# A change to a kernel

A Trainium2 kernel in Tile for eight cores. Each change is traced through the code before it is run; then its result is given, and at the end why.

## The inputs

From the reference program:

~~~python
kernel_name = 'mk_sandwich_d1_jaxref_r4_0dc602'
_drawn_inputs = setup_float32
def setup_float32(seed: int=0):
    np.random.seed(seed)
    _w = jnp.asarray
    def _L0_attn_setup():
        import jax, jax.numpy as jnp
        import numpy as np
        D_MODEL = 256
        NUM_HEADS = 16
        D_K = D_MODEL // NUM_HEADS
        B, S = (4, 512)
        key = jax.random.key(0)
        k1, k2, k3 = jax.random.split(key, 3)
        x = jax.random.normal(k1, (B, S, D_MODEL), dtype=jnp.float32)
        w_qkv = jax.random.normal(k2, (3, NUM_HEADS, D_K, D_MODEL), dtype=jnp.float32) / np.sqrt(D_MODEL)
        w_o = jax.random.normal(k3, (D_MODEL, D_MODEL), dtype=jnp.float32) / np.sqrt(D_MODEL)
        return {'x': x, 'w_qkv': w_qkv, 'w_o': w_o}
    _L0_attn_in = _L0_attn_setup()
    def _L0_ffn_setup():
        import jax, jax.numpy as jnp
        import numpy as np
        D_MODEL, D_FF, RANK = (256, 1024, 64)
        B, S = (4, 1024)
        key = jax.random.key(0)
        ks = jax.random.split(key, 7)
        return {'x': jax.random.normal(ks[0], (B, S, D_MODEL), dtype=jnp.float32), 'U1': jax.random.normal(ks[1], (D_MODEL, RANK), dtype=jnp.float32) * 0.02, 'V1': jax.random.normal(ks[2], (RANK, D_FF), dtype=jnp.float32) * 0.02, 'b1': jnp.zeros((D_FF,), dtype=jnp.float32), 'U2': jax.random.normal(ks[3], (D_FF, RANK), dtype=jnp.float32) * 0.02, 'V2': jax.random.normal(ks[4], (RANK, D_MODEL), dtype=jnp.float32) * 0.02, 'b2': jnp.zeros((D_MODEL,), dtype=jnp.float32)}
    _L0_ffn_in = _L0_ffn_setup()
    _d = {'L0_attn_x': _L0_attn_in['x'], 'L0_attn_w_qkv': _L0_attn_in['w_qkv'], 'L0_attn_w_o': _L0_attn_in['w_o'], 'L0_ffn_U1': _L0_ffn_in['U1'], 'L0_ffn_V1': _L0_ffn_in['V1'], 'L0_ffn_b1': _L0_ffn_in['b1'], 'L0_ffn_U2': _L0_ffn_in['U2'], 'L0_ffn_V2': _L0_ffn_in['V2'], 'L0_ffn_b2': _L0_ffn_in['b2']}
    _x0 = _d['L0_attn_x']
    _d['L0_attn_x'] = jax.random.normal(jax.random.fold_in(jax.random.key(0), 1), (8, 1024, 256), dtype=_x0.dtype)
    del _x0
    return _d
def setup_float32(seed=0):
    import zlib
    import numpy as np
    out = dict(_drawn_inputs(seed))
    spreads = {'L0_ffn_b1': (0.0, 0.1), 'L0_ffn_b2': (0.0, 0.1)}
    factors = {'L0_ffn_U1': 3.59, 'L0_ffn_V1': 3.605}
    for name, (base, spread) in spreads.items():
        noise = np.random.default_rng([zlib.crc32(name.encode()), seed]).standard_normal(out[name].shape)
        drawn = base * np.exp(spread * noise) if base else spread * noise
        out[name] = jnp.asarray(drawn.astype(out[name].dtype))
    for name, factor in factors.items():
        out[name] = (out[name] * factor).astype(out[name].dtype)
    return out
def setup_inputs():
    return {k: jnp.asarray(v).astype(jnp.bfloat16) for k, v in setup_float32(0).items()}
~~~

## The kernel

This version passes the check below.

~~~python
from contextlib import ExitStack
from concourse import mybir
from concourse.libnrt import ArmIdentity
from concourse.kernels.custom_comms.operand import get_peer_info
import concourse.bass as bass
from concourse.masks import make_identity
FP = mybir.dt.float32
BF = mybir.dt.bfloat16
AF = mybir.ActivationFunctionType
ALU = mybir.AluOpType
AX = mybir.AxisListType
EPS = 1e-5
SAFE = 4 * 70.0
NCH = 4
ON_ACT = 2
ENG = [mybir.EngineType.PE, mybir.EngineType.Activation, mybir.EngineType.DVE, mybir.EngineType.Pool]
CW = 256
def input_shard_spec():
    return {"L0_attn_x": (("core_a", "core_b", "hbm"), None, None)}
def kernel(tc, ins, outs):
    nc = tc.nc
    out = outs[0]
    x_d = ins["L0_attn_x"][0].rearrange("(c t p) m -> c p t m", c=NCH, p=128)
    wqkv_d = ins["L0_attn_w_qkv"].rearrange("q h k m -> (q h k) m").rearrange("(r p) m -> p r m", p=128)
    with tc.sbuf_pool(name="const", bufs=1) as cp, \
         tc.sbuf_pool(name="work", bufs=2) as wp, \
         tc.sbuf_pool(name="ptp", bufs=8) as ptp, tc.sbuf_pool(name="gsp", bufs=3) as gp_, \
         tc.psum_pool(name="psp", bufs=1) as psp:
        def bank(b, n=1, dt=FP):
            t = psp.tile([128, 512 * n], FP, name=f"bank{b}_{n}", offset=2048 * b)
            return t[:] if dt == FP else t[:].bitcast(dt)
        pair_n = [0]
        def pair():
            pair_n[0] += 1
            return 2 * ((pair_n[0] - 1) % 3)
        def ms(dt=FP):
            return bank(7, 1, dt)
        xs = [cp.tile([128, 2, 256], BF, name=f"x{c}") for c in range(NCH)]
        wq_sb = cp.tile([128, 6, 256], BF, name="wq_sb")
        wo_sb = cp.tile([128, 2, 256], BF, name="wo_sb")
        u1 = cp.tile([128, 2, 64], BF, name="u1")
        v1 = cp.tile([128, 1024], BF, name="v1")
        u2 = cp.tile([128, 8, 64], BF, name="u2")
        v2 = cp.tile([128, 256], BF, name="v2")
        v2c = cp.tile([128, 1, 256], BF, name="v2c")
        nc.sync.dma_start(out=xs[0][:], in_=x_d[0])
        nc.gpsimd.memset(v1[64:128, :], 0.0)
        nc.gpsimd.memset(v2[64:128, :], 0.0)
        nc.scalar.dma_start(out=wq_sb[:], in_=wqkv_d)
        for c in range(1, NCH):
            nc.sync.dma_start(out=xs[c][:], in_=x_d[c])
        nc.sync.dma_start(out=wo_sb[:], in_=ins["L0_attn_w_o"].rearrange("(r p) d -> p r d", p=128))
        nc.sync.dma_start(out=u1[:], in_=ins["L0_ffn_U1"].rearrange("(c p) r -> p c r", p=128))
        nc.sync.dma_start(out=v1[0:64, :], in_=ins["L0_ffn_V1"][:, :])
        nc.sync.dma_start(out=v1[64:65, :], in_=ins["L0_ffn_b1"][:].unsqueeze(0))
        nc.sync.dma_start(out=u2[:], in_=ins["L0_ffn_U2"].rearrange("(c p) r -> p c r", p=128))
        nc.sync.dma_start(out=v2[0:64, :], in_=ins["L0_ffn_V2"][:, :])
        nc.sync.dma_start(out=v2[64:65, :], in_=ins["L0_ffn_b2"][:].unsqueeze(0))
        warm = cp.tile([128, 512], BF, name="warm")
        ident = cp.tile([128, 128], BF, name="ident")
        nhalf = cp.tile([128, 2], FP, name="nhalf")
        par = cp.tile([128, 2], FP, name="par")
        ind = cp.tile([128, 8], FP, name="ind")
        indb = cp.tile([128, 8], BF, name="indb")
        sq = cp.tile([128, NCH, 2, 2, 64], BF, name="sq")
        big = cp.tile([8, NCH, 2, 2], FP, name="big")
        flag = cp.tile([1, 1], mybir.dt.int32, name="flag")
        wT = cp.tile([128, 3, 2, 256], BF, name="wT")
        woT = cp.tile([128, 2, 256], BF, name="woT")
        va = cp.tile([128, 8, 16, 17], BF, name="va")
        xT = [cp.tile([128, 2, CW], BF, name=f"xT{c}") for c in range(NCH)]
        qs = [cp.tile([128, 2, CW], BF, name=f"qs{c}") for c in range(NCH)]
        qp2 = [cp.tile([128, 2, 8, CW], BF, name=f"qp{c}") for c in range(2)]
        qp = [qp2[c % 2] for c in range(NCH)]
        kT = [cp.tile([128, 2, CW], BF, name=f"kT{c}") for c in range(NCH)]
        x1 = [cp.tile([128, 2, 256], FP, name=f"x1_{c}") for c in range(NCH)]
        res = [cp.tile([128, 256], BF, name=f"res{i}") for i in range(8)]
        pT1 = [cp.tile([128, CW], BF, name=f"pT1_{c}") for c in range(5)]
        ones8 = cp.tile([8, 128], FP, name="ones8")
        qf = [cp.tile([128, 128], BF, name=f"qf{i}") for i in range(8)]
        every = [cp.tile([128, 8, 256], BF, name=f"ev{i}") for i in range(8)]
        def stats(src, tag, split=False):
            k = len(src)
            st = wp.tile([128, 2, 6], FP, name="st" + tag)
            mv = wp.tile([128, 2, 2], FP, name="mv" + tag)
            rs = wp.tile([128, 2], FP, name="rs" + tag)
            for t in range(k):
                nc.vector.bn_stats(st[:, t, :], src[t])
            def rest():
                for t in range(k):
                    nc.vector.bn_aggr(mv[:, t, :], st[:, t, :])
                ve = wp.tile([128, 2], FP, name="ve" + tag)
                nc.vector.tensor_scalar(ve[:, 0:k], mv[:, 0:k, 1], EPS, None, op0=ALU.add)
                nc.gpsimd.tensor_tensor(rs[:, 0:k], ve[:, 0:k], nhalf[:, 0:k], op=ALU.pow)
                return mv, rs
            return rest if split else rest()
        def ln_T(src, dst, tag, split=False):
            k = len(src)
            if split:
                rest = stats(src, tag, True)
                yield -1
                mv, rs = rest()
            else:
                mv, rs = stats(src, tag)
            yield -2 if tag == "a" else -3
            xn = wp.tile([128, 2, 256], BF, name="xn" + tag)
            for t in range(k):
                nc.vector.tensor_scalar(xn[:, t, :], src[t], mv[:, t, 0:1], rs[:, t:t + 1],
                                        op0=ALU.subtract, op1=ALU.mult)
            yield 1 if tag == "a" else 2
            to_T([xn[:, t, :] for t in range(k)], dst)
            yield 2
        def to_T(src, dst):
            k = len(src)
            ps = ms(BF)[:, 0:256 * k].rearrange("p (a q) -> p a q", a=2)
            for mc in range(2):
                for t in range(k):
                    nc.tensor.transpose(ps[:, mc, t * 128:(t + 1) * 128], src[t][:, mc * 128:(mc + 1) * 128], ident[:])
            nc.vector.tensor_copy(dst, ps)
        def wtrans(i):
            ps = bank((0, 1, 6)[i], 1, BF)
            for r in range(2):
                for mc in range(2):
                    nc.tensor.transpose(ps[:, mc * 256 + r * 128:mc * 256 + r * 128 + 128],
                                        wq_sb[:, 2 * i + r, mc * 128:(mc + 1) * 128], ident[:])
            dst = wT[:, i, :, :].rearrange("p c d -> p (c d)")
            return lambda: nc.scalar.copy(dst, ps[:, 0:512])
        def pad_op(eng, c, s_, b, T):
            eng.tensor_scalar(qp[c][32 * s_:32 * s_ + 32, T, 2 * s_ + b, :], qs[c][32 * s_:32 * s_ + 32, T, :],
                              par[32 * s_:32 * s_ + 32, b:b + 1], None, op0=ALU.mult)
        def qk_mm(c, qk, T, dst):
            for mc in range(2):
                nc.tensor.matmul(dst, lhsT=wT[:, qk, mc, T * 128:(T + 1) * 128], rhs=xT[c][:, mc, :], start=(mc == 0), stop=(mc == 1))
        def prep0():
            src = [xs[0][:, t, :] for t in range(2)]
            mv, rs = stats(src, "z")
            yield
            xn = wp.tile([128, 2, 256], BF, name="xnz")
            for t in range(2):
                nc.vector.tensor_scalar(xn[:, t, :], src[t], mv[:, t, 0:1], rs[:, t:t + 1], op0=ALU.subtract, op1=ALU.mult)
            yield
            to_T([xn[:, t, :] for t in range(2)], xT[0][:])
            yield
            q0, k0, q1, k1 = [bank(b)[:, 0:256] for b in (4, 5, 2, 3)]
            qk_mm(0, 0, 0, q0)
            qk_mm(0, 1, 0, k0)
            qk_mm(0, 0, 1, q1)
            qk_mm(0, 1, 1, k1)
            nc.vector.tensor_copy(qs[0][:, 0, :], q0)
            nc.scalar.copy(kT[0][:, 0, :], k0)
            for j in range(8):
                if j < 6:
                    pad_op(nc.vector, 0, j // 2, j % 2, 0)
                else:
                    nc.scalar.activation(qp[0][96:128, 0, j, :], q0[96:128, :], AF.Copy, scale=par[96:128, j % 2:j % 2 + 1])
            nc.scalar.copy(kT[0][:, 1, :], k1)
            nc.vector.tensor_copy(qs[0][:, 1, :], q1)
            yield
            for j in range(8):
                pad_op(nc.vector, 0, j // 2, j % 2, 1)
                if j == 2:
                    yield
            yield
        def v_gen(c):
            ps = ms().rearrange("p (t d) -> p t d", t=2)
            for t in range(2):
                for mc in range(2):
                    nc.tensor.matmul(ps[:, t, :], lhsT=xT[c][:, mc, t * 128:(t + 1) * 128], rhs=wT[:, 2, mc, :],
                                     start=(mc == 0), stop=(mc == 1))
            nc.vector.tensor_copy(va[:, 2 * c:2 * c + 2, :, 0:16], ps.rearrange("p t (h d) -> p t h d", d=16))
            msf[0] = now[0] + 2
            yield 2
        def prep(c):
            yield from ln_T([xs[c][:, t, :] for t in range(2)], xT[c], "a", c == 1)
            if c == 1:
                pb = pair()
            for qk, dst in enumerate((qs[c], kT[c])):
                ps = (bank(pb + qk) if c == 1 else ms()).rearrange("p (t q) -> p t q", t=2)
                for T in range(2):
                    qk_mm(c, qk, T, ps[:, T, :])
                if c == 1 and qk == 1:
                    yield -1
                    nc.scalar.copy(dst[:], ps)
                else:
                    nc.vector.tensor_copy(dst[:], ps)
                if c > 1:
                    msf[0] = now[0] + 2
                    if qk == 0:
                        while now[0] + 2 < last_S[2 * c - 3]:
                            yield -1
                        for h in range(8):
                            nc.sync.dma_start(out=qp[c][16 * h:16 * h + 16, :, h, :], in_=qs[c][16 * h:16 * h + 16, :, :])
                    yield 2 if qk == 0 else -1
                else:
                    yield -1
            nm.append(norms(c))
            if c == 1:
                for s_ in range(4):
                    for b in range(2):
                        pad_op(nc.vector, c, s_, b, slice(0, 2))
            ve[c] = add(v_gen(c), 4 - now[0] if c == 1 else 2, True)
            yield 1
        def norms(c):
            f0 = wp.tile([128, 2, 2, 256], BF, name="f0")
            f1 = wp.tile([128, 2, 2, 128], BF, name="f1")
            for j, t in enumerate((qs[c], kT[c])):
                nc.vector.tensor_tensor(f0[:, j, :, :], t[:], t[:], op=ALU.mult)
                yield
            nc.vector.tensor_tensor(f1[:], f0[:, :, :, 0:128], f0[:, :, :, 128:256], op=ALU.max)
            yield
            nc.vector.tensor_tensor(sq[:, c, :, :, :], f1[:, :, :, 0:64], f1[:, :, :, 64:128], op=ALU.max)
            yield
        def head_norms(g):
            yield 0
            ps = ms()[0:8, :].rearrange("p (c j t q) -> p c j t q", c=2, j=2, t=2)
            nc.tensor.matmul(ps, lhsT=indb[:], rhs=sq[:, 2 * g:2 * g + 2, :, :, :], start=True, stop=True)
            nc.vector.tensor_reduce(big[:, 2 * g:2 * g + 2, :, :], ps, op=ALU.max, axis=AX.X)
            msf[0] = now[0] + 2
            yield 1
        def guard():
            pr = wp.tile([8, NCH, 2], FP, name="pr")
            pm = wp.tile([8, 1], FP, name="pm")
            for c in range(1, NCH):
                nc.vector.tensor_tensor(big[:, c, 1, :], big[:, c, 1, :], big[:, c - 1, 1, :], op=ALU.max)
            nc.vector.tensor_tensor(pr[:], big[:, :, 0, :], big[:, :, 1, :], op=ALU.mult)
            nc.vector.tensor_reduce(pm[:], pr[:], op=ALU.max, axis=AX.XY)
            nc.vector.tensor_scalar(pm[:], pm[:], SAFE * SAFE, None, op0=ALU.is_gt)
            yield 3
            ps = ms()[0:1, 0:1]
            nc.tensor.matmul(ps, lhsT=pm[:], rhs=ones8[:, 0:1], start=True, stop=True)
            nc.vector.tensor_scalar(flag[:], ps, 0.5, None, op0=ALU.is_gt)
            yield 2
        def exact():
            i32 = 128 * 15
            low = cp.tile([128, i32], BF, name="low")
            lowT = cp.tile([128, i32], BF, name="lowT")
            identf = cp.tile([128, 128], FP, name="identf")
            qsA = cp.tile([128, 16, 128], BF, name="qsA")
            kA = cp.tile([128, 2048], BF, name="kA")
            vA = cp.tile([128, 2176], BF, name="vA")
            avA = cp.tile([128, 8, 17], FP, name="avA")
            xA = cp.tile([128, 8, 256], BF, name="xA")
            x1A = cp.tile([128, 8, 256], FP, name="x1A")
            atA = cp.tile([128, 16, 128], BF, name="atA")
            pA = cp.tile([64, 8, 128], BF, name="pA")
            q8 = cp.tile([128, 8, 128], BF, name="q8")
            mx = cp.tile([128, 8], FP, name="mx")
            mp = cp.tile([8, 8, 128], FP, name="mp")
            rc8 = cp.tile([128, 8], FP, name="rc8")
            ptx = cp.tile([128, 8, 128], BF, name="ptx")
            aTx = cp.tile([128, 2, 128], BF, name="aTx")
            xnx = cp.tile([128, 256], BF, name="xnx")
            nc.gpsimd.memset(low[:], 0.0)
            nc.gpsimd.affine_select(out=lowT[:], in_=low[:], pattern=[[1, i32]], base=-896, channel_multiplier=-1,
                                    compare_op=ALU.is_ge, fill=-1e30)
            nc.gpsimd.affine_select(out=low[:], in_=low[:], pattern=[[-1, i32]], base=896, channel_multiplier=1,
                                    compare_op=ALU.is_ge, fill=-1e30)
            make_identity(nc, identf[:])
            for c in range(NCH):
                nc.scalar.copy(qsA[:, 4 * c:4 * c + 4, :].rearrange("p (t h) q -> p h t q", h=2),
                               qs[c][:].rearrange("p h (t q) -> p h t q", t=2))
                nc.scalar.copy(kA[:].rearrange("p (t k) -> p t k", t=2)[:, :, CW * c:CW * c + CW], kT[c][:])
                nc.scalar.copy(xA[:, 2 * c:2 * c + 2, :], xs[c][:])
            for T in range(2):
                nc.scalar.copy(vA[:, 1088 * T:1088 * T + 1088].rearrange("p (k d) -> p k d", k=8), va[:, :, 8 * T:8 * T + 8, :].rearrange("p k h d -> p k (h d)"))
            with tc.For_i(0, 16, hint_engines=()) as u:
                T = u % 2
                i = u // 2
                nc.vector.tensor_tensor(q8[:], qsA[:, bass.ds(u, 1), :].to_broadcast([128, 8, 128]),
                                        ind[:].unsqueeze(2).to_broadcast([128, 8, 128]), op=ALU.mult)
                for h in range(8):
                    sc = bank(hp[2], 2)
                    for b in range(2):
                        nc.tensor.matmul(sc[:, 512 * b:512 * b + 512], lhsT=q8[:, h, :],
                                         rhs=kA[:, bass.ds(T * 1024 + 512 * b, 512)], start=True, stop=True)
                    nc.vector.tensor_tensor(sc, sc, low[:, bass.ds(896 - 128 * i, 1024)], op=ALU.add)
                    nc.vector.tensor_reduce(mx[:, h:h + 1], sc, op=ALU.max, axis=AX.X, negate=True)
                mps = ms()[0:8, 0:128]
                nc.tensor.transpose(mps, mx[:], identf[:])
                nc.vector.tensor_tensor(mp[:], mps.unsqueeze(1).to_broadcast([8, 8, 128]),
                                        identf[0:8, 0:8].unsqueeze(2).to_broadcast([8, 8, 128]), op=ALU.mult)
                nc.vector.memset(avA[:], 0.0)
                with tc.For_i(0, 8, hint_engines=()) as kb:
                    av = bank(6)[:, 0:136].rearrange("p (h d) -> p h d", d=17)
                    sc = bank(hp[2], 2).rearrange("p (h q) -> p h q", h=8)
                    for b in range(2):
                        nc.tensor.matmul(sc[:, 4 * b:4 * b + 4, :], lhsT=kA[:, bass.ds(T * 1024 + kb * 128, 128)],
                                         rhs=q8[:, 4 * b:4 * b + 4, :], start=True, stop=False)
                        nc.tensor.matmul(sc[:, 4 * b:4 * b + 4, :], lhsT=ones8[:], rhs=mp[:, 4 * b:4 * b + 4, :], start=False, stop=True)
                    nc.vector.tensor_tensor(sc, sc, lowT[:, bass.ds(896 - 128 * kb + 128 * i, 128)].unsqueeze(1).to_broadcast([128, 8, 128]), op=ALU.add)
                    nc.scalar.activation(ptx[:], sc, AF.Exp, scale=0.25)
                    for hh in range(8):
                        nc.tensor.matmul(av[:, hh, :], lhsT=ptx[:, hh, :], rhs=vA[:, bass.ds(T * 1088 + kb * 136 + 17 * hh, 17)],
                                         start=(hh == 0), stop=True, skip_group_check=True)
                    nc.vector.tensor_tensor(avA[:], avA[:], av, op=ALU.add)
                nc.vector.reciprocal(rc8[:], avA[:, :, 16])
                nc.vector.tensor_tensor(atA[:, bass.ds(u, 1), :].rearrange("p a (h d) -> p (a h) d", d=16), avA[:, :, 0:16],
                                        rc8[:].unsqueeze(2).to_broadcast([128, 8, 16]), op=ALU.mult)
            nc.scalar.copy(st_at[4][:, 0, :], atA[:, 14:16, :].rearrange("p a q -> p (a q)"))
            with tc.For_i(0, 7, hint_engines=()) as i:
                def turn(src):
                    ps = ms(BF)[:, 0:256].rearrange("p (a q) -> p a q", a=2)
                    for mc in range(2):
                        nc.tensor.transpose(ps[:, mc, :], src(mc), ident[:])
                    nc.vector.tensor_copy(aTx[:], ps)
                turn(lambda mc: atA[:, bass.ds(2 * i + mc, 1), :].rearrange("p a q -> p (a q)"))
                ps = ms()[:, 0:256]
                for dc in range(2):
                    nc.tensor.matmul(ps, lhsT=aTx[:, dc, :], rhs=woT[:, dc, :], start=(dc == 0), stop=(dc == 1))
                moments(ps, "x")
                power("x")
                x1r = x1A[:, bass.ds(i, 1), :].rearrange("p a m -> p (a m)")
                nc.vector.scalar_tensor_tensor(x1r, ps, rst["x"][:, 0:1], xA[:, bass.ds(i, 1), :].rearrange("p a m -> p (a m)"),
                                               op0=ALU.mult, op1=ALU.add)
                moments(x1r, "y")
                power("y")
                nc.vector.tensor_scalar(xnx[:], x1r, mst["y"][:, 0:1], rst["y"][:, 0:1], op0=ALU.subtract, op1=ALU.mult)
                turn(lambda mc: xnx[:, mc * 128:(mc + 1) * 128])
                pp = ms()[0:64, 0:128]
                for mc in range(2):
                    nc.tensor.matmul(pp, lhsT=u1[:, mc, :], rhs=aTx[:, mc, :], start=(mc == 0), stop=(mc == 1))
                nc.vector.tensor_copy(pA[:, bass.ds(i, 1), :].rearrange("p a q -> p (a q)"), pp)
            for i in range(7):
                nc.scalar.copy(x1[i // 2][:, i % 2, :], x1A[:, i, :])
                p = piece_of[i]
                o = 128 * pieces[p].index(i)
                nc.scalar.copy(pT1[p][0:64, o:o + 128], pA[:, i, :])
            for i in range(2):
                H(i, fst[i])
        def normalise(i, av):
            p = piece_of[i]
            t = pieces[p].index(i)
            rc = wp.tile([128, 16], FP, name="rc")
            nc.vector.reciprocal(rc[:], av[:, :, 16])
            nc.vector.tensor_tensor(st_at[p][:, t, :].rearrange("p (h d) -> p h d", d=16), av[:, :, 0:16],
                                    rc[:].unsqueeze(2).to_broadcast([128, 16, 16]), op=ALU.mult)
        def wo_prep():
            ps = ms(BF)[:, 0:512].rearrange("p (a b) -> p a b", a=2)
            for r in range(2):
                for dc in range(2):
                    nc.tensor.transpose(ps[:, dc, r * 128:(r + 1) * 128], wo_sb[:, r, dc * 128:(dc + 1) * 128], ident[:])
            centre(woT, ps, 128, 2)
            yield 2
        def centre(dst, src, p, k):
            st = wp.tile([128, 2, 6], FP, name="stw")
            mv = wp.tile([128, 2, 2], FP, name="mvw")
            for j in range(k):
                nc.vector.bn_stats(st[0:p, j, :], src[:, j, :])
            for j in range(k):
                nc.vector.bn_aggr(mv[0:p, j, :], st[0:p, j, :])
            for j in range(k):
                nc.vector.tensor_scalar(dst[:, j, :], src[:, j, :], mv[0:p, j, 0:1], None, op0=ALU.subtract)
        def v2_prep():
            centre(v2c, v2[:].unsqueeze(1), 128, 1)
            yield 1
        units = [(0, 0, 0), (1, 0, 1), (1, 0, 0), (0, 1, 0), (1, 1, 1), (1, 1, 0)]
        for i in range(2, 8):
            units += [(i, 0, i), (i, 1, i)] + [(i, T, kb) for T in range(2) for kb in range(i)]
        N = len(units)
        a_order = [0, 3, 1, 2, 4, 5]
        for i in range(2, 8):
            u = [n for n in range(N) if units[n][0] == i]
            a_order += [u[0], u[2], u[1]] + u[3:]
        first_of, last_of, last_S = {}, {}, {}
        for n in a_order:
            first_of.setdefault(units[n][0], n)
            last_of[units[n][0]] = n
            last_S[units[n][0]] = max(n, last_S.get(units[n][0], 0))
        pieces = [(0, 1), (2, 3), (4, 5), (6,), (7,)]
        piece_of = {i: k for k, p in enumerate(pieces) for i in p}
        st_sc, st_pt, st_av, st_at = {}, {}, {}, {}
        def S(n):
            i, T, kb = units[n]
            sc = bank(pair(), 2).rearrange("p (h q) -> p h q", h=8)
            st_sc[n] = sc
            kk = kT[kb // 2][:, T, (kb % 2) * 128:(kb % 2) * 128 + 128]
            for b in range(2):
                nc.tensor.matmul(sc[:, 4 * b:4 * b + 4, :], lhsT=kk, rhs=qp[i // 2][:, T, 4 * b:4 * b + 4, (i % 2) * 128:(i % 2) * 128 + 128],
                                 start=True, stop=True)
        def E(n):
            i, T, kb = units[n]
            sc = st_sc.pop(n)
            pt = ptp.tile([128, 8, 128], BF, name="pt")
            st_pt[n] = pt
            nc.scalar.activation(pt[:], sc, AF.Exp, scale=0.25)
            if kb == i:
                nc.gpsimd.affine_select(out=pt[:], in_=pt[:], pattern=[[0, 8], [1, 128]],
                                        base=0, channel_multiplier=-1, compare_op=ALU.is_ge, fill=0.0)
        def A(n):
            i, T, kb = units[n]
            pt = st_pt.pop(n)
            first, last = n == first_of[i], n == last_of[i]
            if first:
                st_av[i] = bank(6)[:, 0:272].rearrange("p (h d) -> p h d", d=17)
            av = st_av[i]
            for hh in range(8):
                nc.tensor.matmul(av[:, T * 8 + hh, :], lhsT=pt[:, hh, :], rhs=va[:, kb, T * 8 + hh, :],
                                 start=(first and hh == 0), stop=last, skip_group_check=True)
            if last:
                p = piece_of[i]
                t = pieces[p].index(i)
                if t == 0:
                    st_at[p] = cp.tile([128, 2, 256], BF, name=f"at{p}")
                normalise(i, av)
                if t == len(pieces[p]) - 1:
                    if p < 4:
                        add(post(p), max(2, 23 - now[0]))
                    else:
                        nc.gpsimd.memset(pT1[p][64:128, 0:128], 1.0)
                        nc.gpsimd.memset(qf[7][64:128, :], 1.0)
        def tok(tile_list, p):
            return [tile_list[i // 2][:, i % 2, :] for i in pieces[p]]
        def post(p):
            k = len(pieces[p])
            W = 128 * k
            at = st_at[p]
            nc.gpsimd.memset(pT1[p][64:128, 0:W], 1.0)
            for i in pieces[p]:
                nc.gpsimd.memset(qf[i][64:128, :], 1.0)
            aT = wp.tile([128, 2, CW], BF, name="aT")
            to_T([at[:, t, :] for t in range(k)], aT[:, :, 0:W])
            yield 2
            ps = ms().rearrange("p (t m) -> p t m", t=2)
            for t in range(k):
                for dc in range(2):
                    nc.tensor.matmul(ps[:, t, :], lhsT=aT[:, dc, t * 128:(t + 1) * 128], rhs=woT[:, dc, :],
                                     start=(dc == 0), stop=(dc == 1))
            osb = wp.tile([128, 2, 256], FP, name="osb")
            nc.vector.tensor_copy(osb[:, 0:k, :], ps[:, 0:k, :])
            msf[0] = now[0] + 2
            mv, rs = stats([osb[:, t, :] for t in range(k)], "b")
            yield -3
            xr, x1r = tok(xs, p), tok(x1, p)
            for t in range(k):
                nc.vector.scalar_tensor_tensor(x1r[t], osb[:, t, :], rs[:, t:t + 1], xr[t], op0=ALU.mult, op1=ALU.add)
            yield -1
            hT = wp.tile([128, 2, CW], BF, name="hT")
            yield from ln_T(x1r, hT[:, :, 0:W], "c")
            pp = ms()[0:64, 0:W]
            for mc in range(2):
                nc.tensor.matmul(pp, lhsT=u1[:, mc, :], rhs=hT[:, mc, 0:W], start=(mc == 0), stop=(mc == 1))
            nc.vector.tensor_copy(pT1[p][0:64, 0:W], pp)
            yield 1
        gst, fst, ccs, hp = {}, {}, [], []
        od = out.rearrange("r (i p) m -> i p r m", p=128)
        home = {ArmIdentity(k, n=128).logical: ArmIdentity(k, n=128).pa for k in range(128)}
        def H(i, ph=None):
            ph = bank(pairH(i), 2) if ph is None else ph
            p = piece_of[i]
            o = 128 * pieces[p].index(i)
            for f in range(8):
                nc.tensor.matmul(ph[:, f * 128:(f + 1) * 128], lhsT=v1[:, f * 128:(f + 1) * 128], rhs=pT1[p][:, o:o + 128], start=True, stop=True)
            fst[i] = ph
        def G(i):
            gst[i] = gp_.tile([128, 8, 128], BF, name="gs")
            nc.scalar.activation(gst[i][:], fst[i].rearrange("p (f q) -> p f q", f=8), AF.Gelu_apprx_tanh)
        def Q(i):
            pq = bank(6)[0:64, 0:128]
            for f in range(8):
                nc.tensor.matmul(pq, lhsT=u2[:, f, :], rhs=gst[i][:, f, :], start=(f == 0), stop=(f == 7))
            fst[i] = pq
        def Qe(i):
            nc.vector.tensor_copy(qf[i][0:64, :], fst[i])
        def F(i):
            ps = bank(hp[2] + i % 2)[:, 0:256]
            nc.tensor.matmul(ps, lhsT=qf[i][:], rhs=v2c[:, 0, :], start=True, stop=True)
            fst[i] = ps
        def O(i):
            nc.vector.scalar_tensor_tensor(res[i][:], fst[i], rst[f"d{i}"][:, 0:1], x1[i // 2][:, i % 2, :], op0=ALU.mult, op1=ALU.add)
        rst, mst = {}, {}
        def moments(src, tag):
            st = wp.tile([128, 6], FP, name="st" + tag)
            mst[tag] = wp.tile([128, 2], FP, name="mv" + tag)
            nc.vector.bn_stats(st[:], src)
            nc.vector.bn_aggr(mst[tag][:], st[:])
            rst[tag] = wp.tile([128, 1], FP, name="rs" + tag)
            nc.vector.tensor_scalar(rst[tag][:], mst[tag][:, 1:2], EPS, None, op0=ALU.add)
        def square(src, tag):
            junk = wp.tile([128, 256], BF, name="junk")
            rst[tag] = wp.tile([128, 1], FP, name="rs" + tag)
            nc.scalar.activation(junk[:], src, AF.Square, scale=0.0625, accum_out=rst[tag][:])
        def add_eps(tag):
            nc.vector.tensor_scalar(rst[tag][:], rst[tag][:], EPS, None, op0=ALU.add)
        def power(tag):
            nc.gpsimd.tensor_tensor(rst[tag][:], rst[tag][:], nhalf[:, 0:1], op=ALU.pow)
        def pairH(i):
            return hp[i % 2]
        def tail_tasks():
            t = {}
            i = 7
            c = {}
            aT = wp.tile([128, 2, 128], BF, name="aT7")
            hT = wp.tile([128, 2, 128], BF, name="hT7")
            xn = wp.tile([128, 256], BF, name="xn7")
            x17 = x1[3][:, 1, :]
            def tr(key, src):
                c[key] = ms(BF)[:, 0:256].rearrange("p (a q) -> p a q", a=2)
                for mc in range(2):
                    nc.tensor.transpose(c[key][:, mc, :], src[:, mc * 128:(mc + 1) * 128], ident[:])
            def proj():
                c["o"] = ms()[:, 0:256]
                for dc in range(2):
                    nc.tensor.matmul(c["o"], lhsT=aT[:, dc, :], rhs=woT[:, dc, :], start=(dc == 0), stop=(dc == 1))
            def pp():
                c["p"] = ms()[0:64, 0:128]
                for mc in range(2):
                    nc.tensor.matmul(c["p"], lhsT=u1[:, mc, :], rhs=hT[:, mc, :], start=(mc == 0), stop=(mc == 1))
            def x1_():
                nc.vector.scalar_tensor_tensor(x17, c["o"], rst["e"][:, 0:1], xs[3][:, 1, :], op0=ALU.mult, op1=ALU.add)
            def norm():
                nc.vector.tensor_scalar(xn[:], x17, mst["f"][:, 0:1], rst["f"][:, 0:1], op0=ALU.subtract, op1=ALU.mult)
            chain = [("PE", .2, lambda: tr("a", st_at[4][:, 0, :])), ("DVE", .25, lambda: nc.vector.tensor_copy(aT[:], c["a"])),
                     ("PE", .3, proj), ("ACT", .45, lambda: square(c["o"], "e")), ("DVE", .1, lambda: add_eps("e")), ("Pool", .55, lambda: power("e")),
                     ("DVE", .4, x1_), ("DVE", .7, lambda: moments(x17, "f")), ("Pool", .55, lambda: power("f")),
                     ("DVE", .25, norm), ("PE", .2, lambda: tr("h", xn)), ("DVE", .25, lambda: nc.vector.tensor_copy(hT[:], c["h"])),
                     ("PE", .2, pp), ("DVE", .25, lambda: nc.vector.tensor_copy(pT1[4][0:64, 0:128], c["p"]))]
            for k, (e, d, f) in enumerate(chain):
                t["c", k] = (e, d, [("c", k - 1)] if k else [], f)
            for i in range(8):
                t["H", i] = ("PE", .55, [("G", i - 2)] + ([("c", len(chain) - 1)] if i == 7 else []), lambda i=i: H(i))
                t["G", i] = ("ACT", .95, [("H", i), ("Q", i - 3)], lambda i=i: G(i))
                t["Q", i] = ("PE", .55, [("G", i), ("Qe", i - 1)], lambda i=i: Q(i))
                t["Qe", i] = ("DVE", .25, [("Q", i)], lambda i=i: Qe(i))
                t["F", i] = ("PE", .2, [("Qe", i), ("O", i - 2)], lambda i=i: F(i))
                if i < ON_ACT:
                    t["B", i] = ("DVE", .7, [("F", i)], lambda i=i: moments(fst[i], f"d{i}"))
                else:
                    t["A", i] = ("ACT", .45, [("F", i)], lambda i=i: square(fst[i], f"d{i}"))
                    t["B", i] = ("DVE", .1, [("A", i)], lambda i=i: add_eps(f"d{i}"))
                t["P", i] = ("Pool", .55, [("B", i)], lambda i=i: power(f"d{i}"))
                t["O", i] = ("DVE", .4, [("P", i)], lambda i=i: O(i))
                t["S", i] = ("Pool", .3, [("O", i), ("S", i - 1)], lambda i=i: send(i))
            return t
        def send(i):
            for arm in tc.SwitchCoreId([mybir.EngineType.Pool, mybir.EngineType.SP], n=128):
                rank = arm.logical % 8
                base = arm.logical - rank
                if rank != 0:
                    to = get_peer_info(arm.pa, home[base])
                    ccs[0].remote_dma(every[i][:, rank, :], res[i][:], remote_sem=ccs[0].sems[i], pid=to.peer_pid,
                                  routing_id=to.peer_routing_id, dma_engine_mask=to.peer_dma_mask)
                else:
                    if i == 0:
                        ccs[0].wait_entry_barrier(synchronizes=[])
                    inc = sum(bin(get_peer_info(home[base + r], arm.pa).peer_dma_mask).count("1") for r in range(1, 8))
                    ccs[0].wait_inc(ccs[0].sems[i], inc, acquire=[every[i][:]])
                    nc.sync.dma_start(out=od[i][:, 1:8, :], in_=every[i][:, 1:8, :])
                    nc.sync.dma_start(out=od[i][:, 0, :], in_=res[i][:])
        def heat2(k, b=None):
            if k > 0:
                ps = bank(hp[2] + 1 if b is None else b)
                for _ in range(k):
                    nc.tensor.matmul(ps, lhsT=warm[:, 0:128], rhs=warm[:], start=True, stop=True)
        def run_tail():
            t = tail_tasks()
            done = {("H", 0): 0.0, ("H", 1): 0.0}
            for k, (e, d, deps, f) in t.items():
                deps[:] = [x for x in deps if x in t]
            after = {k: [] for k in t}
            for k in t:
                for x in t[k][2]:
                    after[x].append(k)
            way = {}
            def length(k):
                if k not in way:
                    way[k] = t[k][1] + .2 + max([length(x) for x in after[k]] + [0]) + (.95 if k[0] == "S" else 0)
                return way[k]
            G(0)
            G(1)
            done.update({("G", 0): 0.1, ("G", 1): 1.0})
            free = {"PE": 0.0, "DVE": 0.0, "ACT": 1.0, "Pool": 0.0}
            left = [k for k in t if k not in done]
            while left:
                best = None
                for k in left:
                    e, d, deps, f = t[k]
                    if all(x in done for x in deps):
                        start = max([free[e]] + [done[x] + .2 for x in deps])
                        key = (int(start / .3), -length(k))
                        if best is None or key < best[0]:
                            best = (key, k, start)
                _, k, start = best
                e, d, deps, f = t[k]
                if e == "PE" and start < 5:
                    heat2(int((start - free[e]) / .43))
                f()
                done[k] = free[e] = start + d
                left.remove(k)
        bg = []
        now = [0]
        held = []
        nm = []
        ve = {}
        msf = [0]
        def add(gen, d=0, front=False, pe=True):
            e = [now[0] + d, gen, pe]
            bg.insert(0, e) if front else bg.append(e)
            return e
        def advance(e):
            try:
                r = next(e[1])
            except StopIteration:
                if e in bg:
                    bg.remove(e)
                return False
            if isinstance(r, tuple):
                held.append(e)
                r = r[1]
            e[0] = now[0] + abs(r)
            e[2] = r > 0
            return True
        def step(force=False, pe=True):
            for e in held or list(bg):
                if force or e[0] <= now[0] and (pe and now[0] >= msf[0] or not e[2]):
                    if e in held:
                        held.remove(e)
                    on_pe = e[2]
                    if advance(e):
                        return on_pe
            return False
        def finish(e):
            while held:
                advance(held.pop())
            while advance(e):
                while held:
                    advance(held.pop())
        with ExitStack() as tail, tc.manual_schedule(engines=set(ENG)):
            nc.vector.memset(warm[:], 0.0)
            make_identity(nc, ident[:])
            nc.gpsimd.memset(nhalf[:], -0.5)
            nc.vector.memset(qp[0][:, 0, :, :], 0.0)
            nc.gpsimd.memset(qp[0][:, 1, :, :], 0.0)
            wps = bank(6)
            def heat(k, ps=None):
                for _ in range(k):
                    nc.tensor.matmul(wps if ps is None else ps, lhsT=warm[:, 0:128], rhs=warm[:], start=True, stop=True)
            heat(9)
            nc.vector.tensor_reduce(par[:], ident[:].rearrange("p (s b d) -> p b s d", b=2, d=16), op=ALU.add, axis=AX.XY)
            nc.vector.tensor_reduce(ind[:], ident[:].rearrange("p (h d) -> p h d", d=16), op=ALU.add, axis=AX.X)
            nc.vector.tensor_copy(indb[:], ind[:])
            nc.gpsimd.memset(ones8[:], 1.0)
            p0 = prep0()
            next(p0)
            wt = [wtrans(i) for i in range(2)]
            wt[0]()
            wt[1]()
            next(p0)
            pe = {1: add(prep(1), 0, False, False)}
            step(True)
            next(p0)
            step(True)
            heat(2, bank(2))
            next(p0)
            wtrans(2)()
            S(0)
            nc.gpsimd.memset(qp[1][:, 0, :, :], 0.0)
            next(p0)
            S(1)
            step(True)
            step(True)
            next(p0)
            nc.gpsimd.memset(va[:, :, :, 16:17], 1.0)
            nc.gpsimd.memset(qp[1][:, 1, :, :], 0.0)
            nxt = 0
            ready_av = 0
            for n in range(N):
                now[0] = n
                if n + 2 < N:
                    i2 = units[n + 2][0]
                    if n + 2 >= 6 and n + 2 == first_of[i2] and i2 % 2 == 0:
                        finish(pe[i2 // 2])
                    S(n + 2)
                E(n)
                for _ in range(2):
                    if nxt < N:
                        m = a_order[nxt]
                        i, T, kb = units[m]
                        if n < m + (3 if kb == i else 2) or n < 5 or (m == first_of[i] and n < ready_av):
                            break
                        if kb // 2 in ve:
                            finish(ve.pop(kb // 2))
                        A(m)
                        nxt += 1
                        if m == last_of[i]:
                            ready_av = n + 2
                if n == 3:
                    pe[2] = add(prep(2), 0, False, False)
                if n == 8:
                    pass
                if n == 20:
                    add(wo_prep(), 0, True)
                if n == 4:
                    nm.append(norms(0))
                if nm and n >= 8 and units[n][0] != units[n][2]:
                    try:
                        next(nm[0])
                    except StopIteration:
                        nm.pop(0)
                if n in (36, 57):
                    add(head_norms(n // 40), 0, True)
                if n == 60:
                    gd = add(guard(), 0, True, False)
                if n == N - 2:
                    finish(gd)
                    unsafe = nc.values_load(flag[:], engines=ENG + [mybir.EngineType.SP], min_val=0, max_val=1)
                if n == 44:
                    add(v2_prep(), 0, False, False)
                if n == 18:
                    pe[3] = add(prep(3), 0, True, False)
                if n == 0:
                    step(True)
                    step(True)
                elif n == 2:
                    step(True)
                    step(True)
                    finish(add(v_gen(0), 0))
                elif n >= 4:
                    if step(pe=n % 2 == 0 or 42 <= n < N - 1):
                        step(pe=False)
            cc = tail.enter_context(tc.collective(replica_groups=[list(range(8))], shared_outs=[e[:] for e in every], sems=8))
            ccs.append(cc)
            hp += [pair(), pair(), pair()]
            heat2(2, hp[0])
            step(True)
            H(0)
            while nxt < N - 1:
                A(a_order[nxt])
                nxt += 1
            H(1)
            while bg:
                step(True)
            A(a_order[nxt])
            bg.clear()
            with tc.If(unsafe > 0, preferred_fallthrough_block=True):
                exact()
            run_tail()
~~~

## The check

Each version is built for the chip and then run in the instruction-level simulator with its race detector on. The run must end, and the outputs must be finite and agree with the reference within bounds. A version can fail by a data race, a semaphore race, a deadlock, NaN or inf, wrong values, a read of memory that it has not written, or a refusal by the build. The simulator fills memory that was never written with NaN and refuses most reads of bytes that still belong to an earlier tile. Tile gives a tile its slot at its first write; tiles of one tag take their slots in the order in which the code first writes them, while other ready work may be reordered; a deadlock over slots is found when the kernel is built.

## Change 1, to the kernel above

~~~diff
--- before.py
+++ after.py
@@ -68,6 +68,7 @@
         wT = cp.tile([128, 3, 2, 256], BF, name="wT")
         woT = cp.tile([128, 2, 256], BF, name="woT")
         va = cp.tile([128, 8, 16, 17], BF, name="va")
+        vb = cp.tile([128, 8, 8, 17], BF, name="vb")
         xT = [cp.tile([128, 2, CW], BF, name=f"xT{c}") for c in range(NCH)]
         qs = [cp.tile([128, 2, CW], BF, name=f"qs{c}") for c in range(NCH)]
         qp2 = [cp.tile([128, 2, 8, CW], BF, name=f"qp{c}") for c in range(2)]
@@ -168,6 +169,8 @@
                     nc.tensor.matmul(ps[:, t, :], lhsT=xT[c][:, mc, t * 128:(t + 1) * 128], rhs=wT[:, 2, mc, :],
                                      start=(mc == 0), stop=(mc == 1))
             nc.vector.tensor_copy(va[:, 2 * c:2 * c + 2, :, 0:16], ps.rearrange("p t (h d) -> p t h d", d=16))
+            if c > 0:
+                nc.sync.dma_start(out=vb[64:128, 2 * c:2 * c + 2, :, :], in_=va[0:64, 2 * c:2 * c + 2, 8:16, :])
             msf[0] = now[0] + 2
             yield 2
         def prep(c):
@@ -355,13 +358,14 @@
             yield 1
         units = [(0, 0, 0), (1, 0, 1), (1, 0, 0), (0, 1, 0), (1, 1, 1), (1, 1, 0)]
         for i in range(2, 8):
-            units += [(i, 0, i), (i, 1, i)] + [(i, T, kb) for T in range(2) for kb in range(i)]
+            units += [(i, 2, i), (i, 3, i)] + [(i, T, kb) for T in range(2) for kb in range(i)]
         N = len(units)
         a_order = [0, 3, 1, 2, 4, 5]
         for i in range(2, 8):
             u = [n for n in range(N) if units[n][0] == i]
-            a_order += [u[0], u[2], u[1]] + u[3:]
+            a_order += [u[2], u[0], u[3], u[1]] + u[4:]
         first_of, last_of, last_S = {}, {}, {}
+        first_s = {i: min(n for n in range(N) if units[n][0] == i) for i in range(8)}
         for n in a_order:
             first_of.setdefault(units[n][0], n)
             last_of[units[n][0]] = n
@@ -373,6 +377,19 @@
             i, T, kb = units[n]
             sc = bank(pair(), 2).rearrange("p (h q) -> p h q", h=8)
             st_sc[n] = sc
+            q0 = (i % 2) * 128
+            if T == 2:
+                for t in range(2):
+                    nc.tensor.matmul(sc[:, 4 * t:4 * t + 4, :].rearrange("p h q -> p (h q)").rearrange("p (h q) -> p h q", q=64),
+                                     lhsT=kT[i // 2][:, t, q0:q0 + 128], rhs=qp[i // 2][:, t, :, q0 + 64:q0 + 128],
+                                     start=True, stop=True)
+                return
+            if T == 3:
+                for t in range(2):
+                    nc.tensor.matmul(sc[64 * t:64 * t + 64, 0:4, :].rearrange("p h q -> p (h q)").rearrange("p (h q) -> p h q", q=64),
+                                     lhsT=kT[i // 2][:, t, q0:q0 + 64], rhs=qp[i // 2][:, t, :, q0:q0 + 64],
+                                     start=True, stop=True)
+                return
             kk = kT[kb // 2][:, T, (kb % 2) * 128:(kb % 2) * 128 + 128]
             for b in range(2):
                 nc.tensor.matmul(sc[:, 4 * b:4 * b + 4, :], lhsT=kk, rhs=qp[i // 2][:, T, 4 * b:4 * b + 4, (i % 2) * 128:(i % 2) * 128 + 128],
@@ -382,8 +399,18 @@
             sc = st_sc.pop(n)
             pt = ptp.tile([128, 8, 128], BF, name="pt")
             st_pt[n] = pt
-            nc.scalar.activation(pt[:], sc, AF.Exp, scale=0.25)
-            if kb == i:
+            w = 4 if T == 3 else 8
+            nc.scalar.activation(pt[:, 0:w, :], sc[:, 0:w, :], AF.Exp, scale=0.25)
+            flat = pt[:].rearrange("p h q -> p (h q)").rearrange("p (h q) -> p h q", q=64)
+            if T == 2:
+                nc.gpsimd.affine_select(out=flat, in_=flat, pattern=[[0, 16], [1, 64]],
+                                        base=64, channel_multiplier=-1, compare_op=ALU.is_ge, fill=0.0)
+            elif T == 3:
+                for t in range(2):
+                    half = flat[64 * t:64 * t + 64, 0:8, :]
+                    nc.gpsimd.affine_select(out=half, in_=half, pattern=[[0, 8], [1, 64]],
+                                            base=0, channel_multiplier=-1, compare_op=ALU.is_ge, fill=0.0)
+            elif kb == i:
                 nc.gpsimd.affine_select(out=pt[:], in_=pt[:], pattern=[[0, 8], [1, 128]],
                                         base=0, channel_multiplier=-1, compare_op=ALU.is_ge, fill=0.0)
         def A(n):
@@ -393,7 +420,16 @@
             if first:
                 st_av[i] = bank(6)[:, 0:272].rearrange("p (h d) -> p h d", d=17)
             av = st_av[i]
-            for hh in range(8):
+            flat = pt[:].rearrange("p h q -> p (h q)").rearrange("p (h q) -> p h q", q=64)
+            for hh in range(16 if T > 1 else 0):
+                t = hh // 8
+                if T == 2:
+                    o, l, r = av[64:128, hh, :], flat[:, hh, :], va[:, kb, hh, :]
+                else:
+                    k = slice(64 * t, 64 * t + 64)
+                    o, l, r = av[0:64, hh, :], flat[k, hh % 8, :], (va[k, kb, hh, :] if t == 0 else vb[k, kb, hh - 8, :])
+                nc.tensor.matmul(o, lhsT=l, rhs=r, start=False, stop=False, skip_group_check=True)
+            for hh in range(8 if T < 2 else 0):
                 nc.tensor.matmul(av[:, T * 8 + hh, :], lhsT=pt[:, hh, :], rhs=va[:, kb, T * 8 + hh, :],
                                  start=(first and hh == 0), stop=last, skip_group_check=True)
             if last:
@@ -667,7 +703,7 @@
                 now[0] = n
                 if n + 2 < N:
                     i2 = units[n + 2][0]
-                    if n + 2 >= 6 and n + 2 == first_of[i2] and i2 % 2 == 0:
+                    if n + 2 >= 6 and n + 2 == first_s[i2] and i2 % 2 == 0:
                         finish(pe[i2 // 2])
                     S(n + 2)
                 E(n)
~~~

### Trace

**Step 1. Hunks in order.**
- `vb`: new const tile `[128, 8, 8, 17]` BF, 2176 bytes per partition.
- `v_gen`: for c > 0, a sync-queue DMA copies `va[0:64, 2c:2c+2, 8:16, :]` to `vb[64:128, 2c:2c+2, :, :]`.
- `units`: diagonal units for i ≥ 2 become T=2 and T=3. The counts are unchanged.
- `a_order`: per i it is now u[2], u[0], u[3], u[1], u[4:].
- `first_s`: the lowest unit index per i, used in the loop's `finish` test.
- `S`: new branches write a score pair (banks 0 to 5), T=2 to both banks and T=3 to the first bank in two partition halves.
- `E`: the activation width is `w`, and there are new affine_selects on Pool.
- `A`: new matmul loops into bank 6. T=2 targets partitions 64:128, and T=3 targets 0:64 with 64-row operands.

**Step 2. Does `vb` hold data before its reads?** Reads are `vb[k, kb, hh - 8, :]` with k = 64:128 and kb = i in 2..7. The writers are c = 1, 2, 3, which cover kb 2..7. Columns 0..15 of the source come from the tensor_copy just above the DMA. Column 16 comes from `nc.gpsimd.memset(va[:, :, :, 16:17], 1.0)`.

Before that memset, `step(True)` runs four times on `prep(1)`. `ln_T` with split yields four times (-1, -2, 1, 2), so `v_gen(1)` has not yet been added and the copy takes ones. `finish(ve.pop(kb // 2))` in the loop precedes `A(m)`, so the DMA is traced before the matmul, and Tile's tracked dependency makes PE wait for it. Both sides take partitions from dim 0 alone. The DMA is sound.

**Step 3. Order of the units.** For i = 2, units 6..11 are (2,2,2), (2,3,2), (2,0,0), (2,0,1), (2,1,0), (2,1,1). The A order is 8, 6, 9, 7, 10, 11, so `first_of[2]` = 8 while S first touches chunk 1 at unit 6. `first_s[2]` = 6 keeps `finish(pe[1])` ahead of `S(6)`. `last_of[2]` = 11 has T=1, so `stop=last` and normalise still happen there. For i = 7 the last unit is (7,1,6), which again has T=1.

**Step 4. Can the eight `pt` slots run out?** At n=5, A(0) and A(3) run and `ready_av` becomes 7. At n=7, A(1) and A(2) run; six tiles are live just before. At n=8, A(4) and A(5) run and `ready_av` becomes 10. At n=10, E(10) makes 6..10 live, five tiles, and A(8) then A(6) pass their tests (10 ≥ 10, 10 ≥ 9). At n=11, A(9) and A(7) run.

A later change of i is similar. The first A waits until u[0]+4, with five tiles live, unless the last A of the old row lags by a trip. The count stays below eight, so no slot cycle appears.

**Step 5. Scores, T=2.** For each t, rhs is `[128, 8, 64]`, 512 columns, into `sc[:, 4t:4t+4, :]`, exactly one bank. Flat group 8t+h is head 8t+h, for queries 64..127 against 128 keys. The mask `base=64`, coefficient 1 on q, -1 on p, keeps q+64 ≥ p, which is causal.

**Step 6. Scores, T=3.** M = 64 and K = 128, with outputs at partitions 0 and 64 of one bank. These are different column tiles on disjoint quadrants, and each `start=True` clears bits only for the quadrants it writes. The PSUM page of the Trainium skill allows different column tiles in one bank. The activation reads `sc[:, 0:4, :]`, all written, and fills `pt[:, 0:4, :]`. A uses `flat[k, hh % 8, :]`, groups 0..7, the same 512 elements.

The mask on partitions 64:128 uses `base=0`, which is right if the channel counts from the operand's start. The Trainium skill does not say, and an absolute count would zero that half, so a small doubt remains.

**Step 7. Accumulation bits in bank 6.** The first A is (i,0,0) with hh = 0 and `start=True` over M = 128, clearing all four quadrants. Heads 0..7 are then set everywhere. T=2 on quadrants 2 and 3 adds to heads 0..7 and overwrites heads 8..15, whose bits are clear. T=3 does the same on quadrants 0 and 1. T=1 units later add. Every head gets its sum, and the denominator column 16 does as well. In program order the values are right.

**Step 8. Which array tiles do the T=3 matmuls in A use?** For hh = 0..7 the line `k = slice(64 * t, 64 * t + 64)` gives k = 0:64, so lhsT `flat[0:64, hh, :]` and `va[0:64, ...]` sit on row tile 0. The output `av[0:64, hh, :]` is column tile 0. For hh = 8..15, k = 64:128, so lhsT and `vb[64:128, ...]` sit on row tile 64. The output is still `av[0:64, hh, :]`: bank 6, quadrants 0 and 1, column tile 0. K = 64 fills two of the four row groups each time.

So hh = 7 and hh = 8 are neighbours on PE, from different row tiles of one 64×64 tiling, into one bank and the same quadrants. Does anything order them? Both are TensorE instructions, with no instruction between them in the loop. The columns differ (119:136 against 136:153), but a collision goes by bank and quadrant, not by address.

The PSUM page of the Trainium skill states that different row tiles cannot access one bank at the same time, that software must order them, and that two such writes into one bank × quadrant raise `PSUM_COLLISION` at four or more fp32 columns. Here there are 17. The TensorE page gives matmuls in distinct row groups a start about 4 ns apart, so they overlap. Starting in program order does not separate them. The DMA wait for `vb` could hold hh = 8 only if its data came late; `finish` of `v_gen` usually runs well before, so that wait cannot be relied on.

**Step 9. Does each row tile have a bank of its own?** No. `av = st_av[i]` is the single bank 6 view for both values of t. The fault recurs for every i from 2 to 7, first at A(7).

**Step 10. Other neighbours.** T=2 matmuls use K = 128, all row groups, so a full-array matmul shares row groups with those around it. The T=3 pairs within one t share a row tile. Only the change at hh = 7 to 8 switches row halves. The Pool selects cover SBUF `pt` only, which Pool may access. `exact` reads `va`, not `vb`, so it is untouched.

**Step 11. Weighing.** Values, slots and written memory hold up. The one fault met on every run is step 8, two row tiles writing bank 6 with nothing between them, which is a PSUM bank conflict. What remains open is whether the check models row-tile overlap; the mask origin in step 6 is a lesser doubt that would show as wrong values. The forecast is a failure by a bank conflict.

Verdict before the run: it fails with a data race (chance of passing: 27 in 100).

### Result

The version failed with a data race.

~~~text
concourse.bass_interp.WorkerRaceCondition: Worker process crashed during simulation: 1 (exit code 1), 2 (exit code 1), 3 (exit code 1), 4 (exit code 1), 5 (exit code 1), 6 (exit code 1), 7 (exit code 1), 8 (exit code 1)
Worker 1 raised bass_rust.PsumBankConflict: PSUM bank conflict (core 0): PE WRITE(bank6_1_514) and the earlier PE WRITE(bank6_1_514) both use PSUM bank 6, partitions 0-31, and nothing orders them: the earlier instruction is PE instruction #362 and engine PE is only synchronized with PE instructions through #262. PSUM collision: two Tensor Engine matmuls from different row tiles (stationary operands at SBUF partitions 0 and 64, tiling mode 64x64) write the same PSUM bank quadrant (partitions 0-63 and 0-63) without ordering. The PE array runs different row tiles of one tiling mode concurrently;  [cut]
Prior Instruction I-561 :  PE Matmult out=[dt.float32@bank6_1_514_set+119:[[512, 64], [1, 17]]] in=[dt.bfloat16@va_145_set+663:[[2176, 64], [1, 17]], dt.bfloat16@pt_429_set+448:[[1024, 64], [1, 64]]] start_tensor_calc=False stop_tensor_calc=False tile_size=(64, 64) tile_position=(0, 0) ldweights=False  layer=timed_kernel
Current Instruction I-562 :  PE Matmult wait:S[DMAHW4_88]>=32 out=[dt.float32@bank6_1_514_set+136:[[512, 64], [1, 17]]] in=[dt.bfloat16@vb_146_set+69904:[[1088, 64], [1, 17]], dt.bfloat16@pt_429_set+65536:[[1024, 64], [1, 64]]] start_tensor_calc=False stop_tensor_calc=False tile_size=(64, 64) tile_position=(64, 0) ldweights=False  layer=timed_kernel
Prior Instruction Traceback:
File "kernel.py", line 718, in kernel
A(m)
File "kernel.py", line 431, in A
nc.tensor.matmul(o, lhsT=l, rhs=r, start=False, stop=False, skip_group_check=True)
~~~

## Trying a fix

Step 8 found this fault. I-561 is hh = 7, from `pt` and `va` partitions 0-63, columns 119 on; I-562 is hh = 8, from `pt` and `vb` partitions 64-127, columns 136 on. Both write bank 6, partitions 0-63, in mode 64x64. K = 128 with zero rows in `vb` removes row tiles.

~~~diff
--- before.py
+++ after.py
@@ -69,5 +69,5 @@
         woT = cp.tile([128, 2, 256], BF, name="woT")
         va = cp.tile([128, 8, 16, 17], BF, name="va")
-        vb = cp.tile([128, 8, 8, 17], BF, name="vb")
+        vb = cp.tile([128, 4, 16, 17], BF, name="vb")
         xT = [cp.tile([128, 2, CW], BF, name=f"xT{c}") for c in range(NCH)]
         qs = [cp.tile([128, 2, CW], BF, name=f"qs{c}") for c in range(NCH)]
@@ -171,5 +171,8 @@
             nc.vector.tensor_copy(va[:, 2 * c:2 * c + 2, :, 0:16], ps.rearrange("p t (h d) -> p t h d", d=16))
             if c > 0:
-                nc.sync.dma_start(out=vb[64:128, 2 * c:2 * c + 2, :, :], in_=va[0:64, 2 * c:2 * c + 2, 8:16, :])
+                vs = (2 * c) % 4
+                for t in range(2):
+                    nc.sync.dma_start(out=vb[64 * t:64 * t + 64, vs:vs + 2, 8 * t:8 * t + 8, :],
+                                      in_=va[0:64, 2 * c:2 * c + 2, 8 * t:8 * t + 8, :])
             msf[0] = now[0] + 2
             yield 2
@@ -423,10 +426,8 @@
             flat = pt[:].rearrange("p h q -> p (h q)").rearrange("p (h q) -> p h q", q=64)
             for hh in range(16 if T > 1 else 0):
-                t = hh // 8
                 if T == 2:
                     o, l, r = av[64:128, hh, :], flat[:, hh, :], va[:, kb, hh, :]
                 else:
-                    k = slice(64 * t, 64 * t + 64)
-                    o, l, r = av[0:64, hh, :], flat[k, hh % 8, :], (va[k, kb, hh, :] if t == 0 else vb[k, kb, hh - 8, :])
+                    o, l, r = av[0:64, hh, :], flat[:, hh % 8, :], vb[:, kb % 4, hh, :]
                 nc.tensor.matmul(o, lhsT=l, rhs=r, start=False, stop=False, skip_group_check=True)
             for hh in range(8 if T < 2 else 0):
@@ -698,4 +699,5 @@
             nc.gpsimd.memset(va[:, :, :, 16:17], 1.0)
             nc.gpsimd.memset(qp[1][:, 1, :, :], 0.0)
+            nc.gpsimd.memset(vb[:], 0.0)
             nxt = 0
             ready_av = 0
~~~

Every A matmul now has K = 128, so no two row tiles exist; zero rows cancel the other half's heads. `vb` stays at 2176 bytes by holding four key blocks. Its new risk is chunk 3 overwriting chunk 1: `v_gen(3)` comes at n = 28 or later, row 3 ends at n = 21. Its memset precedes `v_gen(1)`. The mask origin on partitions 64-127 and faults hidden so far remain the larger doubts. Chance of passing: 82 in 100.

The patched version passed the check.

The pass confirms that the bank 6 conflict is gone and that reusing four key blocks of `vb` gives right values in the simulator; the patched version was not run on a chip. The patch cures the fault. It gives up the half-height T=3 operands and adds a memset, a second DMA and a wait of chunk 3's copies for row 3's reads. The half-width exp stays. No hunk was tested alone.

## Why change 1 failed

The PSUM page of the Trainium skill decides it: different row tiles cannot access one bank at the same time, and software must order them. Before the change every matmul in `A` read all 128 rows of `pt` and `va`, so none was confined to a row half. The page reports error 1004 on silicon at four or more fp32 columns; the same is to be expected on a chip where these writes overlap.

The trace in hindsight. The forecast was right. Step 8 decided it, and step 9's bank argument holds.

Step 4's timetable is false, though its conclusion holds. "At n=5, A(0) and A(3) run and `ready_av` becomes 7": unit 3 is diagonal and needs n ≥ 6, so A(3) runs at 6 and `ready_av` becomes 8. "At n=7, A(1) and A(2) run; six tiles are live just before": they run at n=8, with seven tiles live. A(4) and A(5) come at n=9 (`ready_av` 11), A(8) and A(6) at n=11 with six live, A(9) and A(7) at n=12. The count still stays below eight.

Step 6 left the mask origin open; the patched version keeps those lines, so in the simulator they give right values. Step 11's doubt about row-tile overlap is settled by the message.

To carry over. When a change splits a matmul's contraction over row tiles, check whether matmuls from different row tiles of one tiling mode write the same PSUM bank and quadrant with nothing ordering them; program order on TensorE and disjoint columns do not separate them.
